# Score path reworked: row scores first, kept in SBUF by the Scalar engine, then spread by transposes, with the surrounding PE order rearranged

A Trainium2 kernel in raw Bass, reviewed for correctness before it was run.

## The reference

~~~python
import numpy as np
import jax
import jax.numpy as jnp
def _softmax(x, axis=-1):
    return jax.nn.softmax(x, axis=axis)
def _gelu(x):
    return jax.nn.gelu(x, approximate=True)
def _silu(x):
    return jax.nn.silu(x)
def _sigmoid(x):
    return jax.nn.sigmoid(x)
def _layernorm(x, axis=-1, eps=1e-05):
    m = jnp.mean(x, axis=axis, keepdims=True)
    v = jnp.var(x, axis=axis, keepdims=True)
    return (x - m) / jnp.sqrt(v + eps)
def _scatter_add(tgt, idx, src, axis=0):
    return tgt.at[idx].add(src)
def _segment_sum(src, seg, n):
    return jax.ops.segment_sum(src, seg, n)
kernel_name = 'mk_cond_resid_d4_seqx_r2_d25dea'
def setup_inputs(seed: int=0):
    np.random.seed(seed)
    _w = jnp.asarray
    def _rec_inputs():
        import jax
        import jax.numpy as jnp
        _rk = jax.random.key(seed)
        x = 0.5 + 0.2887 * jax.random.normal(jax.random.fold_in(_rk, 1), (8, 1024, 512), jnp.float32)
        _lenS = 1024 - jax.random.randint(jax.random.fold_in(_rk, 7), (8,), 0, max(1, 1024 // 4) + 1, jnp.int32)
        _lenS2 = 1024 - jax.random.randint(jax.random.fold_in(_rk, 8), (8,), 0, max(1, 1024 // 4) + 1, jnp.int32)
        condB_zX = jax.random.uniform(jax.random.fold_in(_rk, 11), (8,), jnp.float32, 0.0, 0.983423)
        condB_zY = jax.random.uniform(jax.random.fold_in(_rk, 12), (8,), jnp.float32, 0.0, 0.979075)
        condB_zR = jax.random.uniform(jax.random.fold_in(_rk, 13), (8,), jnp.float32, 0.0, 0.9968)
        itok_B_0_2 = jax.random.randint(jax.random.fold_in(_rk, 14), (8,), 0, 3, jnp.int32)
        itok_B_0_7 = jax.random.randint(jax.random.fold_in(_rk, 15), (8,), 0, 8, jnp.int32)
        itok_B_0_6 = jax.random.randint(jax.random.fold_in(_rk, 16), (8,), 0, 7, jnp.int32)
        return (x, condB_zX, condB_zY, condB_zR, itok_B_0_2, itok_B_0_7, itok_B_0_6)
    x, condB_zX, condB_zY, condB_zR, itok_B_0_2, itok_B_0_7, itok_B_0_6 = _rec_inputs()
    def _L0_cond_setup():
        import jax, jax.numpy as jnp
        import numpy as np
        key = jax.random.key(seed)
        k1, k2, k3, k4 = jax.random.split(key, 4)
        B, H, W = (64, 512, 512)
        return {'y': jax.random.uniform(k1, (B, H, W), dtype=jnp.float32), 'zX': jax.random.uniform(k2, (B, 1), dtype=jnp.float32), 'zY': jax.random.uniform(k3, (B, 1), dtype=jnp.float32), 'zR': jax.random.uniform(k4, (B, 1), dtype=jnp.float32), 'dx': 1, 'dy': 1}
    _L0_cond_all = _L0_cond_setup()
    _L0_cond_in = {k: v for k, v in _L0_cond_all.items() if k in ()}
    del _L0_cond_all
    def _L1_cond_setup():
        import jax, jax.numpy as jnp
        import numpy as np
        NEG_INF = -1e+30
        key = jax.random.key(seed)
        k1, k2, k3, k4, k5 = jax.random.split(key, 5)
        B, S, D, A = (16, 512, 512, 128)
        hidden = jax.random.normal(k1, (B, S, D), dtype=jnp.float32)
        W1 = jax.random.normal(k2, (D, A), dtype=jnp.float32) / np.sqrt(D)
        b1 = jax.random.normal(k3, (A,), dtype=jnp.float32) * 0.01
        v = jax.random.normal(k4, (A,), dtype=jnp.float32) / np.sqrt(A)
        prompt_type_ids = jax.random.randint(k5, (B,), 0, 3, dtype=jnp.int32)
        return {'hidden': hidden, 'W1': W1, 'b1': b1, 'v': v, 'prompt_type_ids': prompt_type_ids}
    _L1_cond_all = _L1_cond_setup()
    _L1_cond_in = {k: v for k, v in _L1_cond_all.items() if k in ('W1', 'b1', 'v')}
    del _L1_cond_all
    def _L2_cond_setup():
        import jax, jax.numpy as jnp
        import numpy as np
        S, O, H = (8, 512, 512)
        B, N = (32, 256)
        key = jax.random.key(seed)
        k1, k2, k3, k4 = jax.random.split(key, 4)
        x = jax.random.normal(k1, (B, N, H), dtype=jnp.float32)
        subject_id = jax.random.randint(k2, (B,), 0, S)
        wbound = jnp.sqrt(2.0 / 6.0) * jnp.sqrt(3.0 / H)
        weight = jax.random.uniform(k3, (S, O, H), minval=-wbound, maxval=wbound, dtype=jnp.float32)
        bbound = 1.0 / jnp.sqrt(H)
        bias = jax.random.uniform(k4, (S, O), minval=-bbound, maxval=bbound, dtype=jnp.float32)
        return {'x': x, 'subject_id': subject_id, 'weight': weight, 'bias': bias}
    _L2_cond_all = _L2_cond_setup()
    _L2_cond_in = {k: v for k, v in _L2_cond_all.items() if k in ('weight', 'bias')}
    del _L2_cond_all
    def _L3_cond_setup():
        import jax, jax.numpy as jnp
        import numpy as np
        N_PROFILES = 8
        HIDDEN = 512
        BOTTLENECK = 128
        EPS = 1e-05
        key = jax.random.key(seed)
        ks = jax.random.split(key, 8)
        B, S, H, K, P = (16, 1024, HIDDEN, BOTTLENECK, N_PROFILES)
        down_w = jax.random.normal(ks[0], (P, H, K), dtype=jnp.float32) * (1.0 / np.sqrt(H))
        down_b = jax.random.normal(ks[1], (P, K), dtype=jnp.float32) * 0.01
        up_w = jax.random.normal(ks[2], (P, K, H), dtype=jnp.float32) * (1.0 / np.sqrt(K))
        up_b = jax.random.normal(ks[3], (P, H), dtype=jnp.float32) * 0.01
        ln_g = jnp.ones((P, H), dtype=jnp.float32)
        ln_b = jnp.zeros((P, H), dtype=jnp.float32)
        hidden = jax.random.normal(ks[4], (B, S, H), dtype=jnp.float32)
        profile_ids = jax.random.randint(ks[5], (B,), 0, P)
        return {'hidden': hidden, 'profile_ids': profile_ids, 'down_w': down_w, 'down_b': down_b, 'up_w': up_w, 'up_b': up_b, 'ln_g': ln_g, 'ln_b': ln_b}
    _L3_cond_all = _L3_cond_setup()
    _L3_cond_in = {k: v for k, v in _L3_cond_all.items() if k in ('down_w', 'down_b', 'up_w', 'up_b', 'ln_g', 'ln_b')}
    del _L3_cond_all
    return {'x': x, 'condB_zX': condB_zX, 'condB_zY': condB_zY, 'condB_zR': condB_zR, 'itok_B_0_2': itok_B_0_2, 'itok_B_0_7': itok_B_0_7, 'itok_B_0_6': itok_B_0_6, 'L1_cond_W1': _L1_cond_in['W1'], 'L1_cond_b1': _L1_cond_in['b1'], 'L1_cond_v': _L1_cond_in['v'], 'L2_cond_weight': _L2_cond_in['weight'], 'L2_cond_bias': _L2_cond_in['bias'], 'L3_cond_down_w': _L3_cond_in['down_w'], 'L3_cond_down_b': _L3_cond_in['down_b'], 'L3_cond_up_w': _L3_cond_in['up_w'], 'L3_cond_up_b': _L3_cond_in['up_b'], 'L3_cond_ln_g': _L3_cond_in['ln_g'], 'L3_cond_ln_b': _L3_cond_in['ln_b']}
def reference(x, condB_zX, condB_zY, condB_zR, itok_B_0_2, itok_B_0_7, itok_B_0_6, L1_cond_W1, L1_cond_b1, L1_cond_v, L2_cond_weight, L2_cond_bias, L3_cond_down_w, L3_cond_down_b, L3_cond_up_w, L3_cond_up_b, L3_cond_ln_g, L3_cond_ln_b):
    import jax
    import jax.numpy as jnp
    def _L0_cond_ref(y, zX, zY, zR, dx, dy):
        import jax, jax.numpy as jnp
        import numpy as np
        yp_x = jnp.pad(y, ((0, 0), (0, 0), (1, 1)), mode='reflect')
        lap_x = (yp_x[:, :, :-2] - 2.0 * y + yp_x[:, :, 2:]) / (dx * dx)
        yp_y = jnp.pad(y, ((0, 0), (1, 1), (0, 0)), mode='reflect')
        lap_y = (yp_y[:, :-2, :] - 2.0 * y + yp_y[:, 2:, :]) / (dy * dy)
        du_dt = zX[:, :, None] * lap_x + zY[:, :, None] * lap_y + zR[:, :, None] * y * (1.0 - y)
        return du_dt
    def _L1_cond_ref(hidden, W1, b1, v, prompt_type_ids):
        import jax, jax.numpy as jnp
        import numpy as np
        NEG_INF = -1e+30
        B, S, D = hidden.shape
        attn_in = jnp.tanh(jnp.einsum('bsd,da->bsa', hidden, W1) + b1)
        scores = jnp.einsum('bsa,a->bs', attn_in, v)
        idx = jnp.arange(S)
        j = idx[:, None]
        l = idx[None, :]
        prefix_m = l <= j
        postfix_m = l >= j
        cloze_m = l != j
        pt = prompt_type_ids[:, None, None]
        mask = jnp.where(pt == 0, prefix_m[None], jnp.where(pt == 1, postfix_m[None], cloze_m[None]))
        masked_scores = jnp.where(mask, scores[:, None, :], NEG_INF)
        p = jax.nn.softmax(masked_scores, axis=-1)
        cnt = jnp.sum(mask, axis=-1).astype(hidden.dtype)
        pooled = jnp.einsum('bjl,bld->bjd', p, hidden) / cnt[..., None]
        return pooled
    def _L2_cond_ref(x, subject_id, weight, bias):
        import jax, jax.numpy as jnp
        import numpy as np
        S, O, H = (8, 512, 512)
        B, N = (32, 256)
        W = weight[subject_id]
        b = bias[subject_id]
        y = jnp.einsum('bnh,boh->bno', x, W) + b[:, None, :]
        return y
    def _L3_cond_ref(hidden, profile_ids, down_w, down_b, up_w, up_b, ln_g, ln_b):
        import jax, jax.numpy as jnp
        import numpy as np
        N_PROFILES = 8
        HIDDEN = 512
        BOTTLENECK = 128
        EPS = 1e-05
        Wd = down_w[profile_ids]
        bd = down_b[profile_ids][:, None]
        Wu = up_w[profile_ids]
        bu = up_b[profile_ids][:, None]
        g = ln_g[profile_ids][:, None]
        b = ln_b[profile_ids][:, None]
        z = jax.nn.relu(jnp.einsum('bsh,bhk->bsk', hidden, Wd) + bd)
        y = hidden + jnp.einsum('bsk,bkh->bsh', z, Wu) + bu
        mu = jnp.mean(y, axis=-1, keepdims=True)
        var = jnp.mean(jnp.square(y - mu), axis=-1, keepdims=True)
        return (y - mu) * jax.lax.rsqrt(var + EPS) * g + b
    x = x + _L0_cond_ref(x, condB_zX[:, None], condB_zY[:, None], condB_zR[:, None], 1, 1)
    x = x + _L1_cond_ref(x, L1_cond_W1, L1_cond_b1, L1_cond_v, itok_B_0_2)
    x = x + _L2_cond_ref(x, itok_B_0_7, L2_cond_weight, L2_cond_bias)
    x = x + _L3_cond_ref(x, itok_B_0_6, L3_cond_down_w, L3_cond_down_b, L3_cond_up_w, L3_cond_up_b, L3_cond_ln_g, L3_cond_ln_b)
    return x
_drawn_inputs = setup_inputs
def setup_inputs(seed=0):
    import zlib
    import numpy as np
    out = dict(_drawn_inputs(seed))
    spreads = {'L3_cond_ln_g': (1.0, 0.2), 'L3_cond_ln_b': (0.0, 0.1)}
    factors = {'L1_cond_W1': 8.0,
     'L1_cond_b1': 8.0,
     'L1_cond_v': 8.0,
     'L3_cond_down_b': 8.0,
     'L3_cond_up_b': 7.821}
    for name, (base, spread) in spreads.items():
        noise = np.random.default_rng([zlib.crc32(name.encode()), seed]).standard_normal(out[name].shape)
        drawn = base * np.exp(spread * noise) if base else spread * noise
        out[name] = jnp.asarray(drawn.astype(out[name].dtype))
    for name, factor in factors.items():
        out[name] = (out[name] * factor).astype(out[name].dtype)
    return out
~~~

## The kernel before

This version passed the check below.

Parts that the change does not touch are left out, as marked.

~~~python
from contextlib import ExitStack
import numpy as np
import concourse.bass as bass
from concourse import mybir
F32 = mybir.dt.float32
F32R = mybir.dt.float32r
I32 = mybir.dt.int32
ALU = mybir.AluOpType
ACT = mybir.ActivationFunctionType
AX = mybir.AxisListType
P = 128
BIG = -1.0e30
EPS = 1e-5
TABLE = 7
Z_X, Z_Y, CENTRE, MINUS_R, IS_PREFIX, IS_POSTFIX, IS_CLOZE = range(7)
def wait_past(eng, sem, count):
    if isinstance(count, int) and count <= 0:
        return
    eng.wait_ge(sem, count)
class Chain:
    def __init__(self, sem, per_batch):
        self.sem, self.per_batch, self.n = sem, per_batch, 0
    def start(self):
        assert self.n in (0, self.per_batch)
        self.n = 0
    def mark(self, ins):
        ins.then_inc(self.sem, 1)
        self.n += 1
    def wait(self, eng, batch):
        eng.wait_ge(self.sem, batch * self.per_batch + self.n)
def build(nc, x, condB_zX, condB_zY, condB_zR, itok_B_0_2, itok_B_0_7, itok_B_0_6,
          L1_W1, L1_b1, L1_v, L2_w, L2_b, L3_dw, L3_db, L3_uw, L3_ub, L3_g, L3_b, out):
    B, S, D = x.shape
    A = L1_W1.shape[1]
    NJ = S // P
    KD = D // P
    NC = NJ // 2
    NSUB, NPROF = L2_w.shape[0], L3_dw.shape[0]
    assert A == P and NJ == 8 and KD == 4
    HALF = S // 2
    NB = NJ * NJ
    MASK = P + NB + NJ
    YB, XB, OB = 3, 2, 4
    with ExitStack() as ctx:
        def sb(name, shape, dt=F32):
            return ctx.enter_context(nc.sbuf_tensor(name, shape, dt))
        def ps(name, cols):
            return ctx.enter_context(nc.psum_tensor(name, [P, cols], F32))
        def sem(name):
            return ctx.enter_context(nc.semaphore(name))
# ... lines 51 to 76 left out
        for q in range(2):
            with nc.sbuf_tensor(f"x1t{q}", [P, KD, S], F32) as a:
                x1t.append(a)
            x2l.append(sb(f"x2l{q}", [P, KD, S], F32R))
            with nc.sbuf_tensor(f"x1{q}", [P, KD, NJ, P], F32) as a:
# ... lines 82 to 115 left out
        NF = 5
        front_ps = ctx.enter_context(nc.psum_tensor("front_ps", [P, NF, 512], F32))
        pair_a = front_ps[:, 0:2, :].rearrange("p b n -> p (b n)")
        pair_b = front_ps[:, 2:4, :].rearrange("p b n -> p (b n)")
        cbank = front_ps[:, 4, :]
        hidden_ps = (cbank, pair_a[:, 0:512])
        row_ps = [ys[0][:, :], ys[1][:, :], ys[2][:, :], cbank, ys[0][:, :], ys[1][:, :], ys[2][:, :], ys[0][:, :]]
        W_PARTS = ((0, 1), (2,), (3,))
        w_ps = (pair_b, cbank, pair_a[:, 0:D])
        SN, ZG = cbank[:, 0:NJ], cbank[:, NJ:2 * NJ]
        BZ = pair_a[:, 512:513]
        GROUPS = ((0, 3), (3, 6), (6, 8))
        GROUP_BANK = ((0, 1, 2), (3, 4, 2))
        GROUP_ORDER = (2, 0, 1)
        NG = len(GROUPS)
        off = [0]
        def cols(n):
            off[0] += n
            return small[:, off[0] - n:off[0]]
        MI = cols(NJ)
        MDIAG, MCAR, M, NEGM = cols(NJ), cols(NJ), cols(NJ), cols(NJ)
        KM = cols(NB)
        ARG = cols(2 * NJ + NB)
        EX = cols(2 * NJ + NB)
        E_ROW, KAP, ALH = EX[:, 0:NJ], EX[:, NJ:NJ + NB], EX[:, NJ + NB:]
        ZD, CC, ZT, RZ, AL = cols(NJ), cols((KD + 1) * NJ), cols(NJ), cols(NJ), cols(NJ)
        ZT2 = cols(NJ)
        const_in = sem("const_in")
        scalars_in = sem("scalars_in")
        ends_made = sem("ends_made")
        edges_in = sem("edges_in")
        strip_made = sem("strip_made")
        beside_made = sem("beside_made")
        rows_summed = sem("rows_summed")
        rows_taken = sem("rows_taken")
        const_made = sem("const_made")
        table_made = sem("table_made")
        cur_ready = sem("cur_ready")
        wt_loaded = sem("wt_loaded")
        row_loaded = sem("row_loaded")
        up_loaded = sem("up_loaded")
        halo = sem("halo")
        c_done = sem("c_done")
        pool_a = sem("pool_a")
        scaled_rows = sem("scaled_rows")
        around = sem("around")
        own_done = sem("own_done")
        l0_done = sem("l0_done")
        xt_ps = sem("xt_ps")
        x1t_ready = sem("x1t_ready")
        h_ps = sem("h_ps")
        th_ready = sem("th_ready")
        sc_ps = sem("sc_ps")
        sn_ps = sem("sn_ps")
        sb_read = sem("sb_read")
        arg_ready = sem("arg_ready")
        ex_ready = sem("ex_ready")
        negm_ready = sem("negm_ready")
        p_exp = sem("p_exp")
        g_ps = sem("g_ps")
        cc_ready = sem("cc_ready")
        al_ready = sem("al_ready")
        pn_ready = sem("pn_ready")
        al_ps = sem("al_ps")
        pt_ps = sem("pt_ps")
        alb_ready = sem("alb_ready")
        pt_ready = sem("pt_ready")
        p_mm = sem("p_mm")
        x2s = sem("x2s")
        x2h_ready = sem("x2h_ready")
        x2l_ready = sem("x2l_ready")
        wn_ready = sem("wn_ready")
        v_ps = sem("v_ps")
        vh_ready = sem("vh_ready")
        vl_ready = sem("vl_ready")
# ... lines 191 to 225 left out
        CREDIT = NJ
        LAST, FIRST_LAST = B - 1, 2
        SEEDED = (3, 4, 5, 6)
        CONST_DMAS, SCALAR_DMAS, CONST_MADE = 3, 4, 3
        X_DMAS = [5] + [2] * (NC - 1)
        BELOW_DMAS = [1] * (NC - 1) + [4]
        def before(t, ring):
            return t - ring if t >= ring else max(u for u in range(NJ) if u % ring == t % ring) - NJ
        def half(h):
            return slice(h * HALF, (h + 1) * HALF)
        def blk(j):
            return slice(j * P, (j + 1) * P)
        def following(m):
# ... lines 239 to 248 left out
        def _(sp):
# ... lines 250 to 266 left out
            def load_constants():
                sp.dma_start(w1[:, :, :], L1_W1.rearrange("(k p) a -> p k a", p=P)).then_inc(const_in, 16)
                sp.dma_start(b1_col[:, :], col(L1_b1)).then_inc(const_in, 16)
                sp.dma_start(v_col[:, :], col(L1_v)).then_inc(const_in, 16)
            def load_x(n, c):
                r0, size = c * 2 * P, 2 * P
                wait_past(sp, l0_done, NC * (n - 1) + c + 1)
                def get(dst, lo, hi):
                    src = x[bass.ds(n, 1), lo:hi, :]
# ... lines 276 to 302 left out
            def load_linear(n):
# ... lines 304 to 311 left out
                sp.dma_start(b_col[:, :], L2_b[bass.ds(subject, 1), :].rearrange(
                    "s (k p) -> p (s k)", p=P), allow_slow_non_contiguous=True).then_inc(wt_loaded, 16)
                wait_past(sp, bz_ready, n)
                sp.dma_start(bd_col[:, :], L3_db[bass.ds(profile, 1), :].rearrange("s p -> p s")
# ... lines 316 to 356 left out
        def _(pool):
# ... lines 358 to 410 left out
            def left_and_right(m, c):
                pool.wait_ge(halo, NC * m + c + 1)
                wait_past(pool, l0_done, NC * m + c - 1)
                pool.tensor_tensor(xd[:, c % 2, :, :], xn[:, c, :, 0:D], xn[:, c, :, 2:D + 2],
                                   ALU.add).then_inc(pool_a, 1)
# ... lines 416 to 420 left out
            def bias_rest(n, q):
# ... lines 422 to 424 left out
                pool.tensor_tensor(rest, rows[P // 2:P, :], rest.bitcast(F32),
                                   ALU.subtract).then_inc(bias_ready, 1)
                pool.wait_ge(bias_ready, n + 1)
            def root(b, t):
# ... lines 429 to 437 left out
            def rest_up(n, q):
                pool.wait_ge(wuh_ready, n + 1)
                pool.tensor_tensor(wul[:, q, :], wu[:, :], wuh[:, q, :].bitcast(F32),
                                   ALU.subtract).then_inc(wul_ready, 1)
            def rest_x2(n, q, k):
                pool.wait_ge(x2h_ready, KD * n + k + 1)
                pool.wait_ge(x2s, NG * (KD * n + k + 1))
                pool.tensor_tensor(x2l[q][:, k, :], x2f[:, k % 2, :], x2h[q][:, k, :].bitcast(F32),
                                   ALU.subtract).then_inc(x2l_ready, 1)
            def second_program(n, m, q):
                add_below(m, 0)
# ... lines 449 to 526 left out
        def _(pe):
            mm = pe.matmul
            def split_product(dst, parts, first, last):
                for q, (lhs, rhs) in enumerate(parts):
                    ins = mm(dst, lhs, rhs, start=first and q == 0, stop=last and q == len(parts) - 1,
                             skip_group_check=True)
                return ins
            def transpose_x1(n, q, c):
                pe.wait_ge(l0_done, NC * n + c + 1)
                wait_past(pe, *((wtl_ready, 3 * n - 2), (wtl_ready, 3 * n), (x1t_ready, NC * n + 1),
                                (x1t_ready, NC * n + 2))[c])
                pair = (pair_b, pair_a)[c % 2]
                for k in range(KD):
                    for j in range(2):
                        ins = pe.transpose(pair[:, k * 2 * P + j * P:k * 2 * P + (j + 1) * P],
                                           x1[q][:, k, 2 * c + j, :], ident[:, :])
                ins.then_inc(xt_ps, 1)
            def sum_rows(t):
                pe.wait_ge(x_loaded[t // 2], 16)
                if t >= 4:
                    pe.wait_ge(rows_taken, (1, 2, 3, 5)[t - 4])
                mm(row_ps[t], beside, xn[:, t // 2, t % 2, 1:D + 1], start=True, stop=False, skip_group_check=True)
                if t == 0:
                    pe.wait_ge(ends_made, 1)
                    pe.wait_ge(edges_in, 64)
                mm(row_ps[t], ends[:, t, :], edges, start=False, stop=True, skip_group_check=True
                   ).then_inc(rows_summed, 1)
            def score_hidden(n, q, h):
                pe.wait_ge(x1t_ready, NC * n + 2 * h + 2)
                if h == 0:
                    wait_past(pe, x2s, KD * NG * n)
                    wait_past(pe, wtl_ready, 3 * n - 1)
                for k in range(KD):
                    ins = mm(hidden_ps[h], w1[:, k, :], x1t[q][:, k, half(h)],
                             start=k == 0, stop=k == KD - 1)
                ins.then_inc(h_ps, 1)
            def spread_scores(n, h):
                pe.wait_ge(th_ready, 2 * n + h + 1)
                pe.wait_ge(x1t_ready, NC * n + 3)
                mm(pair_b[:, half(h)], v_col[:, 0:1].to_broadcast([P, P]), th[:, half(h)], start=True, stop=True
                   ).then_inc(sc_ps, 1)
            def scores_by_row(n):
                pe.wait_ge(th_ready, 2 * n + 2)
                for j in range(NJ):
                    ins = mm(SN[:, j:j + 1], th[:, blk(j)], v_col[:, :], start=True, stop=True)
                ins.then_inc(sn_ps, 1)
            def down_through_w(n):
                pe.wait_ge(wn_ready, n + 1)
                pe.wait_ge(th_ready, 2 * n + 2)
                for hb in range(KD):
                    for ob in range(KD):
                        ins = mm(pair_a[:, blk(hb)], wn[:, ob, blk(hb)], wd[:, ob, :],
                                 start=ob == 0, stop=ob == KD - 1)
                ins.then_inc(v_ps, 1)
            def down_bias(n):
                pe.wait_ge(wn_ready, n + 1)
                for ob in range(KD):
                    ins = mm(BZ, wd[:, ob, :], b_col[:, ob:ob + 1], start=ob == 0, stop=ob == KD - 1)
                ins.then_inc(bz_ps, 1)
            def block_sums(n):
                pe.wait_ge(ex_ready, n + 1)
                mm(ZG, ones[:, :], E_ROW, start=True, stop=True).then_inc(g_ps, 1)
            def transpose_w(n, part):
                if part == 0:
                    pe.wait_ge(x2s, KD * NG * (n + 1))
                for hb in W_PARTS[part]:
                    if hb == 3:
                        pe.wait_ge(zf_ready, 4 * n + 2)
                    for ob in range(KD):
                        ins = pe.transpose(w_ps[part][:, (hb - W_PARTS[part][0]) * D + ob * P:
                                                      (hb - W_PARTS[part][0]) * D + (ob + 1) * P],
                                           wn[:, ob, blk(hb)], ident[:, :])
                ins.then_inc(wt_ps, 1)
            def transpose_p(n, h):
# ... lines 601 to 603 left out
                for j in range(4 * h, 4 * h + 4):
                    ins = pe.transpose(pair_a[:, blk(j)], pn[:, blk(j)], ident[:, :])
                ins.then_inc(pt_ps, 1)
            def transpose_alpha(n):
# ... lines 608 to 629 left out
            def adapter_down(n, q):
                pe.wait_ge(x2s, KD * NG * n + 3 * NG)
                pe.wait_ge(vl_ready, n + 1)
                for h, ks in ((0, (0, 1, 2)), (1, (0, 1, 2)), (0, (3,)), (1, (3,))):
# ... lines 634 to 639 left out
                    if k == KD - 1:
                        ins.then_inc(z_ps, 1)
            def linear(b, q, t):
                y = ys[t % YB]
                if t == 0:
# ... lines 645 to 676 left out
            def program(b, n, m, q):
                if n is None and m is None:
                    adapter_up(b, 1 - q, 3)
                    linear(b, 1 - q, 4)
                    linear(b, 1 - q, 5)
                    adapter_up(b, 1 - q, 4)
                    linear(b, 1 - q, 6)
                    adapter_up(b, 1 - q, 5)
                    adapter_up(b, 1 - q, 6)
                    linear(b, 1 - q, 7)
                    adapter_up(b, 1 - q, 7)
                    return
                if n is None and b is None:
                    pe.wait_ge(dve_setup, 1)
                    for _ in range(3):
                        mm(cbank, rows[:, 0:P], rows[:, :], start=True, stop=True)
                    pe.wait_ge(beside_made, 1)
                    for t in range(6):
                        sum_rows(t)
                    pe.wait_ge(const_made, 1)
                    transpose_x1(m, 1 - q, 0)
                    sum_rows(6)
                    transpose_x1(m, 1 - q, 1)
                    sum_rows(7)
                    transpose_x1(m, 1 - q, 2)
                    pe.wait_ge(const_in, 16 * CONST_DMAS)
                    pe.wait_ge(rows_taken, 4)
                    score_hidden(m, 1 - q, 0)
                    transpose_x1(m, 1 - q, 3)
                    score_hidden(m, 1 - q, 1)
                    spread_scores(m, 0)
                    down_bias(m)
                    spread_scores(m, 1)
                    scores_by_row(m)
                    down_through_w(m)
                    pe.wait_ge(const_made, CONST_MADE)
                    block_sums(m)
                    transpose_p(m, 0)
                    return
                if n is not None:
                    transpose_alpha(n)
                    transpose_p(n, 1)
                if b is not None:
                    adapter_up(b, 1 - q, 3)
                if n is not None:
                    pool_blocks(n, q, 0, (0,))
                    pool_blocks(n, q, 0, (1,))
                    pool_blocks(n, q, 0, (2,))
                if b is not None:
                    linear(b, 1 - q, 4)
                if n is not None:
                    pool_blocks(n, q, 1, (0, 1))
# ... lines 729 to 734 left out
                if b is not None:
                    linear(b, 1 - q, 5)
                if n is not None:
                    pool_blocks(n, q, 3, (0, 1))
                    pool_blocks(n, q, 3, (2,))
                if b is not None:
                    linear(b, 1 - q, 6)
                    adapter_up(b, 1 - q, 5)
                    linear(b, 1 - q, 7)
                    adapter_up(b, 1 - q, 6)
                if n is not None:
# ... lines 746 to 752 left out
                if n is not None:
                    spread_bias(n, q)
                    transpose_w(n, 2)
                    linear(n, q, 0)
                if m is not None:
                    transpose_x1(m, 1 - q, 1)
                if n is not None:
                    linear(n, q, 1)
                if m is not None:
                    transpose_x1(m, 1 - q, 2)
                    score_hidden(m, 1 - q, 0)
                if n is not None:
                    adapter_up(n, q, 0)
                if m is not None:
                    transpose_x1(m, 1 - q, 3)
                    spread_scores(m, 0)
                if n is not None:
                    adapter_up(n, q, 1)
                if m is not None:
                    score_hidden(m, 1 - q, 1)
                    down_bias(m)
                    spread_scores(m, 1)
                    scores_by_row(m)
                    down_through_w(m)
                    block_sums(m)
                if n is not None:
                    linear(n, q, 2)
                    linear(n, q, 3)
                    adapter_up(n, q, 2)
                if m is not None:
                    transpose_p(m, 0)
            run(pe, program)
        @block.scalar
        def _(act):
            def copy(dst, src):
                return act.activation(dst, src, ACT.Identity)
            def reflect(m, c):
                act.wait_ge(x_loaded[c], 16 * X_DMAS[c] * m + 16)
                copy(xn[:, c, :, 0:D + 2:D + 1], xn[:, c, :, 2:D:D - 3]).then_inc(halo, 1)
            def scale_rows(m, c):
                act.wait_ge(cur_ready, m + 1)
                act.wait_ge(below_added[c], 16 * BELOW_DMAS[c] * m)
# ... lines 795 to 806 left out
            def centre(m, c):
                act.wait_ge(around, NC * (m - 1) + c + 1)
                act.activation(xd[:, c % 2, :, :], xn[:, c, :, 1:D + 1], ACT.Identity,
                               bias=cur[:, CENTRE:CENTRE + 1], scale=cur[:, MINUS_R:MINUS_R + 1]
                               ).then_inc(c_done, 1)
            def keep_x1t(n, q, c):
                act.wait_ge(xt_ps, NC * n + c + 1)
                wait_past(act, y_ps, NJ * (n - 2) + 2 * c + 2)
                pair = (pair_b, pair_a)[c % 2]
                copy(x1t[q][:, :, c * 2 * P:(c + 1) * 2 * P],
                     pair[:, :].rearrange("p (k q) -> p k q", k=KD)).then_inc(x1t_ready, 1)
            def hidden(n, h):
                wait_past(act, p_mm, KD * n)
                act.wait_ge(h_ps, 2 * n + h + 1)
                act.activation(th[:, half(h)], hidden_ps[h], ACT.Tanh,
                               bias=b1_col[:, 0:1]).then_inc(th_ready, 1)
            def small_exps(n):
                act.wait_ge(arg_ready, n + 1)
                wait_past(act, g_ps, n)
                act.activation(EX, ARG, ACT.Exp).then_inc(ex_ready, 1)
            def row_exps(n):
                act.wait_ge(negm_ready, n + 1)
                for j in range(NJ):
                    ins = act.activation(pn[:, blk(j)], pn[:, blk(j)], ACT.Exp, bias=NEGM[:, j:j + 1],
                                         accum_out=ZD[:, j:j + 1])
                ins.then_inc(p_exp, 1)
            def round_v(n):
                act.wait_ge(v_ps, n + 1)
                wait_past(act, z_ps, 2 * n)
                copy(vh[:, :, :], pair_a[:, 0:KD * P].rearrange("p (k q) -> p k q", k=KD)
                     ).then_inc(vh_ready, 1)
            def round_w(n, part):
                lo, hi = W_PARTS[part][0], W_PARTS[part][-1] + 1
                act.wait_ge(wt_ps, 3 * n + part + 1)
                wait_past(act, y_ps, NJ * n)
                copy(wth[:, lo:hi, :], w_ps[part].rearrange("p (k q) -> p k q", k=hi - lo)
                     ).then_inc(wth_ready, 1)
            def round_up(n, q):
                act.wait_ge(up_loaded, 16 * n + 16)
                wait_past(act, y_free, NJ * (n - 1) + CREDIT)
                copy(wuh[:, q, :], wu[:, :]).then_inc(wuh_ready, 1)
            def round_bias(n, q):
                act.wait_ge(row_loaded, 96 * n + 96)
                wait_past(act, y_free, NJ * (n - 1) + CREDIT)
                copy(bias[:, q, :], rows[:, :]).then_inc(bias_h, 1)
            def keep_p(n, h):
                act.wait_ge(pt_ps, 2 * n + h + 1)
# ... lines 854 to 857 left out
            def keep_alpha(n):
                act.wait_ge(al_ps, n + 1)
                wait_past(act, x2s, KD * NG * n)
                copy(alb[:, :], pair_b[:, :]).then_inc(alb_ready, 1)
            def round_x2(n, q, k):
                act.wait_ge(x2s, NG * (KD * n + k + 1))
                copy(x2h[q][:, k, :], x2f[:, k % 2, :]).then_inc(x2h_ready, 1)
            def adapter_relu(n, h):
                act.wait_ge(bz_ready, n + 1)
# ... lines 867 to 872 left out
            def keep_bias(n):
                act.wait_ge(bias_ps, n + 1)
                copy(bias_all[:, :], ys[2][:, :]).then_inc(bias_kept, 1)
            def seed(b, t):
                act.wait_ge(y_free, NJ * b + before(t, YB) + 1 + CREDIT)
                copy(ys[t % YB][:, :], bias_all[:, :]).then_inc(y_seeded, 1)
            def keep_x3(b, t):
                act.wait_ge(y_ps, NJ * b + t + 1)
                act.wait_ge(base_stored[t % XB], 16 * (NJ // XB * b + t // XB) + 16)
                copy(x3[:, t % XB, :], ys[t % YB][:, :]).then_inc(x3_ready, 1)
            def scale(b, t):
                o = o_sb[:, t % OB, :]
# ... lines 885 to 891 left out
            def keep_last_x3(t):
# ... lines 893 to 895 left out
                else:
                    act.wait_ge(base_stored[t % XB], 16 * (NJ // XB * LAST + t // XB) + 16)
                copy(x3[:, t % XB, :], ys[t % YB][:, :]).then_inc(x3_ready, 1)
            def store_last(t):
                act.wait_ge(last_sum, t - FIRST_LAST + 1)
                act.dma_start(out[LAST:LAST + 1, blk(t), :].rearrange("b p d -> p (b d)"),
                              o_sb[:, t % OB, :]).then_inc(last_stored[t % OB], 16)
            def second_program(n, m, e, q):
# ... lines 904 to 928 left out
                scale_rows(m, 3)
                centre(m, 2)
                keep_x1t(m, 1 - q, 1)
                keep_bias(n)
                keep_x3(n, 0)
                store_base(n, 0)
                centre(m, 3)
                keep_x3(n, 1)
                store_base(n, 1)
                keep_x1t(m, 1 - q, 2)
                hidden(m, 0)
                reflect(e, 0)
                reflect(e, 1)
                keep_x1t(m, 1 - q, 3)
                scale_rows(e, 0)
                round_up(m, 1 - q)
                centre(e, 0)
                hidden(m, 1)
                scale(n, 0)
                seed(n, 3)
                round_bias(m, 1 - q)
            def program(b, n, m, q):
                if n is None and m is None:
                    keep_last_x3(2)
                    seed(b, 4)
                    keep_last_x3(3)
                    scale(b, 1)
                    seed(b, 5)
                    keep_last_x3(4)
                    seed(b, 6)
                    store_last(2)
                    for t in range(5, NJ):
                        keep_last_x3(t)
                        store_last(t - 2)
# ... lines 963 to 965 left out
                if n is None and b is None:
# ... lines 967 to 970 left out
                    first_centre(1)
                    reflect(m, 2)
                    scale_sides(1)
                    reflect(m, 3)
                    first_centre(2)
                    scale_sides(2)
                    keep_x1t(m, 1 - q, 0)
                    scale_sides(3)
                    first_centre(3)
                    keep_x1t(m, 1 - q, 1)
                    keep_x1t(m, 1 - q, 2)
                    hidden(m, 0)
                    keep_x1t(m, 1 - q, 3)
                    round_up(m, 1 - q)
                    hidden(m, 1)
                    round_bias(m, 1 - q)
                    return
                e = following(m)
                if b is None:
                    second_program(n, m, e, q)
                    return
                small_exps(n)
                row_exps(n)
                round_v(n)
                keep_x3(b, 2)
                store_base(b, 2)
                if m is not None:
                    scale_rows(m, 1)
                keep_x3(b, 3)
                store_base(b, 3)
                seed(b, 4)
# ... lines 1002 to 1048 left out
                store_base(n, 0)
                keep_x3(n, 1)
                store_base(n, 1)
                if e is not None:
                    reflect(e, 0)
                    reflect(e, 1)
                if m is not None:
                    keep_x1t(m, 1 - q, 2)
                if m is not None:
                    hidden(m, 0)
                if m is not None:
                    keep_x1t(m, 1 - q, 3)
                if e is not None:
                    scale_rows(e, 0)
                if m is not None:
                    round_up(m, 1 - q)
                if e is not None:
                    centre(e, 0)
                if m is not None:
                    hidden(m, 1)
                scale(n, 0)
                seed(n, 3)
                if m is not None:
                    round_bias(m, 1 - q)
            run(act, program)
            for q in range(OB):
                direct = len([t for t in range(FIRST_LAST, NJ) if t % OB == q])
                act.wait_ge(stored[q], 16 * (B * NJ // OB - direct) + 16)
                act.wait_ge(last_stored[q], 16 * direct)
        @block.vector
        def _(dve):
            opening = Chain(dve_opening, 3)
            front = Chain(dve_front, 21)
            back = Chain(dve_back, NJ)
            def by_j(a):
                return a.rearrange("p (a b) -> p a b", b=NJ)
            def make_table():
# ... lines 1086 to 1113 left out
                link(dve.tensor_scalar(cloze, table[:, IS_PREFIX, :], -1.0, 1.0, ALU.mult, ALU.add))
                dve.tensor_tensor(cloze, cloze, table[:, IS_POSTFIX, :], ALU.subtract).then_inc(table_made, 1)
                dve.wait_ge(table_made, 1)
            def take_scalars(n):
                opening.start()
                wait_past(dve, c_done, NC * n)
                wait_past(dve, dve_opening, opening.per_batch * n)
                dve.tensor_copy(cur[:, :], table[:, :, bass.ds(n, 1)].rearrange("p a b -> p (a b)")
# ... lines 1122 to 1131 left out
            def add_around(m, c):
                dve.wait_ge(scaled_rows, NC * m + c + 1)
                dve.wait_ge(pool_a, NC * m + c + 1)
                dve.scalar_tensor_tensor(out=xu[:, c, :, :], in0=xd[:, c % 2, :, :], scalar=cur[:, Z_X:Z_X + 1],
                                         in1=xu[:, c, :, :], op0=ALU.mult, op1=ALU.add
# ... lines 1137 to 1156 left out
            def times_x(m, c):
                dve.wait_ge(c_done, NC * m + c + 1)
                dve.tensor_tensor(xd[:, c % 2, :, :], xd[:, c % 2, :, :], xn[:, c, :, 1:D + 1],
                                  ALU.mult).then_inc(own_done, 1)
            def diffuse(m, q, c):
                dve.wait_ge(own_done, NC * m + c + 1)
                wait_past(dve, y_ps, NJ * (m - 2) + 2 * c + 2)
                dve.tensor_tensor(x1[q][:, :, 2 * c:2 * c + 2, :].rearrange("p k j i -> p j k i"),
# ... lines 1165 to 1167 left out
            def add_identity(n):
                dve.wait_ge(wt_loaded, 64 * n + 64)
                diagonal = wn[:, :, :].rearrange("p k h -> p (k h)")
                for k in range(KD):
                    d = diagonal[:, k * (D + P):k * (D + P) + P]
                    ins = dve.tensor_tensor(d, d, ident[:, :], ALU.add)
                ins.then_inc(wn_ready, 1)
            def mask_scores(n, h):
                if h == 0:
                    dve.wait_ge(dve_opening, opening.per_batch * n + opening.per_batch)
                wait_past(dve, pt_ps, 2 * n)
                spread = pair_b[:, half(h)].rearrange("p (j l) -> p j l", l=P)
                own_mask = mask[:, 0:P].rearrange("p (o l) -> p o l", o=1).to_broadcast([P, NJ // 2, P])
                dve.wait_ge(sc_ps, 2 * n + h + 1)
                if h == 0:
                    front.start()
                front.mark(dve.tensor_tensor(pn[:, half(h)].rearrange("p (j l) -> p j l", l=P),
                                             spread, own_mask, ALU.add))
                dve.tensor_reduce(MI[:, 4 * h:4 * h + 4], spread, AX.X, ALU.max).then_inc(sb_read, 1)
            def maxima(n):
                front.wait(dve, n)
                front.mark(dve.tensor_reduce(MDIAG, pn[:, :].rearrange("p (j l) -> p j l", l=P),
                                             AX.X, ALU.max))
                dve.wait_ge(sb_read, 2 * n + 2)
                mi_all = MI.rearrange("p (o i) -> p o i", o=1).to_broadcast([P, NJ, NJ])
                front.mark(dve.tensor_tensor(by_j(KM), by_j(mask[:, P:P + NB]), mi_all, ALU.add))
                front.wait(dve, n)
                front.mark(dve.tensor_reduce(MCAR, by_j(KM), AX.X, ALU.max))
                dve.wait_ge(sn_ps, n + 1)
                front.mark(dve.tensor_tensor(ARG[:, 0:NJ], SN, MI, ALU.subtract))
                front.wait(dve, n)
                front.mark(dve.tensor_tensor(M, MDIAG, MCAR, ALU.max))
                mcar_all = MCAR.rearrange("p (j o) -> p j o", o=1).to_broadcast([P, NJ, NJ])
                front.mark(dve.tensor_tensor(by_j(ARG[:, NJ:NJ + NB]), by_j(KM), mcar_all, ALU.subtract))
                front.wait(dve, n)
                wait_past(dve, p_exp, n)
                dve.tensor_scalar(NEGM, M, -1.0, None, ALU.mult).then_inc(negm_ready, 1)
                dve.tensor_tensor(ARG[:, NJ + NB:], MCAR, M, ALU.subtract).then_inc(arg_ready, 1)
            def rest_v(n):
                dve.wait_ge(vh_ready, n + 1)
                dve.tensor_tensor(vl[:, :, :], pair_a[:, 0:KD * P].rearrange("p (k q) -> p k q", k=KD),
                                  vh[:, :, :].bitcast(F32), ALU.subtract).then_inc(vl_ready, 1)
            def block_weights(n):
                dve.wait_ge(g_ps, n + 1)
                dve.wait_ge(ex_ready, n + 1)
                front.mark(dve.tensor_tensor(prod[:, 0, :, :], ZG.rearrange("p (o i) -> p o i", o=1
                                             ).to_broadcast([P, NJ, NJ]), by_j(KAP), ALU.mult))
                front.wait(dve, n)
                dve.tensor_reduce(CC[:, 0:NJ], prod[:, 0, :, :], AX.X, ALU.add).then_inc(cc_ready, 1)
            def row_weights(n):
                dve.wait_ge(cc_ready, n + 1)
                front.mark(dve.tensor_tensor(ZT, ALH, CC[:, 0:NJ], ALU.mult))
                dve.wait_ge(p_exp, n + 1)
                front.wait(dve, n)
                front.mark(dve.tensor_tensor(ZT2, ZT, ZD, ALU.add))
                front.wait(dve, n)
                front.mark(dve.tensor_tensor(ZT, ZT2, mask[:, P + NB:MASK], ALU.mult))
                front.wait(dve, n)
                front.mark(dve.reciprocal(RZ, ZT))
                front.wait(dve, n)
                wait_past(dve, al_ps, n)
                dve.tensor_tensor(AL, ALH, RZ, ALU.mult).then_inc(al_ready, 1)
# ... lines 1230 to 1239 left out
            def rest_w(n, part):
                lo, hi = W_PARTS[part][0], W_PARTS[part][-1] + 1
                dve.wait_ge(wth_ready, 3 * n + part + 1)
                dve.tensor_tensor(wtl[:, lo:hi, :], w_ps[part].rearrange("p (k q) -> p k q", k=hi - lo),
                                  wth[:, lo:hi, :].bitcast(F32), ALU.subtract).then_inc(wtl_ready, 1)
            def carry_products(n, k):
                dve.wait_ge(p_mm, KD * n + k + 1)
# ... lines 1247 to 1254 left out
            def carry_sums(n, k):
                front.wait(dve, n)
                front.mark(dve.tensor_reduce(carry(k), prod[:, k % 2, :, :], AX.X, ALU.add))
            def add_carry(n, k, g):
                if g == GROUP_ORDER[0]:
                    wait_past(dve, x2h_ready, KD * n + k - 1)
                    wait_past(dve, x2l_ready, KD * n + k - 1)
                    if k == 0:
                        dve.wait_ge(alb_ready, n + 1)
                        wait_past(dve, zl_ready, 2 * n)
                    front.wait(dve, n)
                j0, j1 = GROUPS[g]
                for j in range(j0, j1):
# ... lines 1268 to 1272 left out
            def rest_z(n, h):
                dve.wait_ge(zf_ready, 4 * n + 2 * h + 2)
                dve.tensor_tensor(zl[:, half(h)], zf[:, half(h)], zh[:, half(h)].bitcast(F32),
                                  ALU.subtract).then_inc(zl_ready, 1)
            def moments(b, t):
                r = t % OB
# ... lines 1279 to 1291 left out
            def subtract_mean(b, q, t):
                dve.wait_ge(g_loaded, 16 * b + 16)
                dve.scalar_tensor_tensor(out=o_sb[:, t % OB, :], in0=ys[t % YB][:, :],
                                         scalar=mv[:, t % OB, 0:1], in1=g_row[:, q, :],
                                         op0=ALU.subtract, op1=ALU.mult).then_inc(y_free, 1)
            def sum_last(t):
                dve.wait_ge(rstd_ready, NJ * LAST + t + 1)
# ... lines 1299 to 1468 left out
_INS = ["x", "condB_zX", "condB_zY", "condB_zR", "itok_B_0_2", "itok_B_0_7", "itok_B_0_6",
        "L1_cond_W1", "L1_cond_b1", "L1_cond_v", "L2_cond_weight", "L2_cond_bias", "L3_cond_down_w",
        "L3_cond_down_b", "L3_cond_up_w", "L3_cond_up_b", "L3_cond_ln_g", "L3_cond_ln_b"]
def kernel(**inputs):
# ... lines 1473 to 1476 left out
    for name in _INS:
        a = np.ascontiguousarray(inputs[name])
        arrays[f"in_{name}"] = a
        args.append(nc.dram_tensor(f"in_{name}", a.shape, mybir.dt.from_np(a.dtype),
                                   kind="ExternalInput").ap())
    out = nc.dram_tensor("out_0", inputs["x"].shape, F32, kind="ExternalOutput").ap()
# ... lines 1483 to 1485 left out
~~~

## The change

The scores `th·v` used to be computed twice on the PE: once spread over all partitions with a broadcast `v_col`, and once by row into `SN`. The new version computes only the row form, four blocks per half. The Scalar engine copies each half to SBUF as `SNS`, and `spread_scores` builds the spread form by transposing a broadcast column of `SNS`. `down_through_w`, `linear(n, q, 2)` and `block_sums` are reordered so that the PE has work while the copies run, and `SNS` reuses the last eight columns of `CC`.

~~~diff
--- before.py
+++ after.py
@@ -139,8 +139,9 @@
         EX = cols(2 * NJ + NB)
         E_ROW, KAP, ALH = EX[:, 0:NJ], EX[:, NJ:NJ + NB], EX[:, NJ + NB:]
         ZD, CC, ZT, RZ, AL = cols(NJ), cols((KD + 1) * NJ), cols(NJ), cols(NJ), cols(NJ)
         ZT2 = cols(NJ)
+        SNS = CC[:, KD * NJ:(KD + 1) * NJ]
         const_in = sem("const_in")
         scalars_in = sem("scalars_in")
         ends_made = sem("ends_made")
         edges_in = sem("edges_in")
@@ -166,8 +167,9 @@
         h_ps = sem("h_ps")
         th_ready = sem("th_ready")
         sc_ps = sem("sc_ps")
         sn_ps = sem("sn_ps")
+        sn_kept = sem("sn_kept")
         sb_read = sem("sb_read")
         arg_ready = sem("arg_ready")
         ex_ready = sem("ex_ready")
         negm_ready = sem("negm_ready")
@@ -559,26 +561,28 @@
                 for k in range(KD):
                     ins = mm(hidden_ps[h], w1[:, k, :], x1t[q][:, k, half(h)],
                              start=k == 0, stop=k == KD - 1)
                 ins.then_inc(h_ps, 1)
-            def spread_scores(n, h):
+            def scores_by_row(n, h):
                 pe.wait_ge(th_ready, 2 * n + h + 1)
-                pe.wait_ge(x1t_ready, NC * n + 3)
-                mm(pair_b[:, half(h)], v_col[:, 0:1].to_broadcast([P, P]), th[:, half(h)], start=True, stop=True
-                   ).then_inc(sc_ps, 1)
-            def scores_by_row(n):
-                pe.wait_ge(th_ready, 2 * n + 2)
-                for j in range(NJ):
+                for j in range(4 * h, 4 * h + 4):
                     ins = mm(SN[:, j:j + 1], th[:, blk(j)], v_col[:, :], start=True, stop=True)
                 ins.then_inc(sn_ps, 1)
-            def down_through_w(n):
+            def spread_scores(n, h):
+                pe.wait_ge(sn_kept, 2 * n + h + 1)
+                pe.wait_ge(x1t_ready, NC * n + 3)
+                for j in range(4 * h, 4 * h + 4):
+                    ins = pe.transpose(pair_b[:, blk(j)], SNS[:, j:j + 1].to_broadcast([P, P]), ident[:, :])
+                ins.then_inc(sc_ps, 1)
+            def down_through_w(n, hbs):
                 pe.wait_ge(wn_ready, n + 1)
                 pe.wait_ge(th_ready, 2 * n + 2)
-                for hb in range(KD):
+                for hb in hbs:
                     for ob in range(KD):
                         ins = mm(pair_a[:, blk(hb)], wn[:, ob, blk(hb)], wd[:, ob, :],
                                  start=ob == 0, stop=ob == KD - 1)
-                ins.then_inc(v_ps, 1)
+                if KD - 1 in hbs:
+                    ins.then_inc(v_ps, 1)
             def down_bias(n):
                 pe.wait_ge(wn_ready, n + 1)
                 for ob in range(KD):
                     ins = mm(BZ, wd[:, ob, :], b_col[:, ob:ob + 1], start=ob == 0, stop=ob == KD - 1)
@@ -703,13 +707,14 @@
                     pe.wait_ge(rows_taken, 4)
                     score_hidden(m, 1 - q, 0)
                     transpose_x1(m, 1 - q, 3)
                     score_hidden(m, 1 - q, 1)
+                    scores_by_row(m, 0)
+                    scores_by_row(m, 1)
+                    down_bias(m)
                     spread_scores(m, 0)
-                    down_bias(m)
                     spread_scores(m, 1)
-                    scores_by_row(m)
-                    down_through_w(m)
+                    down_through_w(m, range(KD))
                     pe.wait_ge(const_made, CONST_MADE)
                     block_sums(m)
                     transpose_p(m, 0)
                     return
@@ -764,20 +769,24 @@
                 if n is not None:
                     adapter_up(n, q, 0)
                 if m is not None:
                     transpose_x1(m, 1 - q, 3)
-                    spread_scores(m, 0)
+                    scores_by_row(m, 0)
                 if n is not None:
                     adapter_up(n, q, 1)
                 if m is not None:
+                    spread_scores(m, 0)
                     score_hidden(m, 1 - q, 1)
                     down_bias(m)
+                    scores_by_row(m, 1)
+                    down_through_w(m, (0,))
                     spread_scores(m, 1)
-                    scores_by_row(m)
-                    down_through_w(m)
+                    down_through_w(m, (1, 2, 3))
+                if n is not None:
+                    linear(n, q, 2)
+                if m is not None:
                     block_sums(m)
                 if n is not None:
-                    linear(n, q, 2)
                     linear(n, q, 3)
                     adapter_up(n, q, 2)
                 if m is not None:
                     transpose_p(m, 0)
@@ -819,8 +828,12 @@
                 wait_past(act, p_mm, KD * n)
                 act.wait_ge(h_ps, 2 * n + h + 1)
                 act.activation(th[:, half(h)], hidden_ps[h], ACT.Tanh,
                                bias=b1_col[:, 0:1]).then_inc(th_ready, 1)
+            def keep_scores(n, h):
+                act.wait_ge(sn_ps, 2 * n + h + 1)
+                wait_past(act, sc_ps, 2 * n)
+                copy(SNS[:, 4 * h:4 * h + 4], SN[:, 4 * h:4 * h + 4]).then_inc(sn_kept, 1)
             def small_exps(n):
                 act.wait_ge(arg_ready, n + 1)
                 wait_past(act, g_ps, n)
                 act.activation(EX, ARG, ACT.Exp).then_inc(ex_ready, 1)
@@ -940,11 +953,13 @@
                 reflect(e, 0)
                 reflect(e, 1)
                 keep_x1t(m, 1 - q, 3)
                 scale_rows(e, 0)
+                keep_scores(m, 0)
                 round_up(m, 1 - q)
                 centre(e, 0)
                 hidden(m, 1)
+                keep_scores(m, 1)
                 scale(n, 0)
                 seed(n, 3)
                 round_bias(m, 1 - q)
             def program(b, n, m, q):
@@ -982,8 +997,10 @@
                     hidden(m, 0)
                     keep_x1t(m, 1 - q, 3)
                     round_up(m, 1 - q)
                     hidden(m, 1)
+                    keep_scores(m, 0)
+                    keep_scores(m, 1)
                     round_bias(m, 1 - q)
                     return
                 e = following(m)
                 if b is None:
@@ -1060,13 +1077,15 @@
                     keep_x1t(m, 1 - q, 3)
                 if e is not None:
                     scale_rows(e, 0)
                 if m is not None:
+                    keep_scores(m, 0)
                     round_up(m, 1 - q)
                 if e is not None:
                     centre(e, 0)
                 if m is not None:
                     hidden(m, 1)
+                    keep_scores(m, 1)
                 scale(n, 0)
                 seed(n, 3)
                 if m is not None:
                     round_bias(m, 1 - q)
@@ -1192,10 +1211,10 @@
                 mi_all = MI.rearrange("p (o i) -> p o i", o=1).to_broadcast([P, NJ, NJ])
                 front.mark(dve.tensor_tensor(by_j(KM), by_j(mask[:, P:P + NB]), mi_all, ALU.add))
                 front.wait(dve, n)
                 front.mark(dve.tensor_reduce(MCAR, by_j(KM), AX.X, ALU.max))
-                dve.wait_ge(sn_ps, n + 1)
-                front.mark(dve.tensor_tensor(ARG[:, 0:NJ], SN, MI, ALU.subtract))
+                dve.wait_ge(sn_kept, 2 * n + 2)
+                front.mark(dve.tensor_tensor(ARG[:, 0:NJ], SNS, MI, ALU.subtract))
                 front.wait(dve, n)
                 front.mark(dve.tensor_tensor(M, MDIAG, MCAR, ALU.max))
                 mcar_all = MCAR.rearrange("p (j o) -> p j o", o=1).to_broadcast([P, NJ, NJ])
                 front.mark(dve.tensor_tensor(by_j(ARG[:, NJ:NJ + NB]), by_j(KM), mcar_all, ALU.subtract))
~~~

## The check

The check is the build for the chip, then a run in the instruction-level simulator with its race detector on. The run must end, and the outputs must be finite and agree with the reference within bounds. The ways it can end:

A. it passes
B. a data race: two accesses to the same memory (SBUF, PSUM or DRAM) that nothing orders, a PSUM bank conflict among them
C. a semaphore race: a wait that different increments can meet, or an increment or clear that is not ordered with a wait and can change what the wait sees
D. deadlock or hang: instructions wait on each other for ever, whether the build finds the cycle, the simulator stops, or the run times out
E. NaN or inf turns up in an output or on the way
F. wrong values: finite, but they differ from the reference by more than the check allows
G. a read of memory that was never written or still holds another tile's data, or an access out of bounds
H. the build refuses the kernel: no space, an operand or instruction that the hardware rules do not allow, or a check of the builder such as low-precision accumulation
I. the chip stops the program with an error

## The review, before the run

**Values.** `SNS[:, j:j+1].to_broadcast([P, P])` as the transpose input gives `out[m, i] = SNS[i, j]` for every `m`, which is the layout `mask_scores` expects. A step-0 `[P, P]` operand was already used as the stationary side with `v_col`. The visible fp32 transposes use the same `ident`. `ARG[:, 0:NJ]` now subtracts `MI` from the same numbers that were spread, so numerics do not get worse.

**SNS over CC.** `CC` has `(KD + 1) * NJ` columns and `block_weights` uses the first `NJ`. The last eight therefore appear to be `carry(3)`.
- Old carry against the new `SNS` write: `score_hidden` waits for `x2s` at `KD * NG * n`. That reaches `keep_scores` through `h_ps`, `th_ready` and `sn_ps`.
- `SNS` reads against the new carry write: the DVE has passed `sc_ps` at 2n+2 in `mask_scores`, and its own read in `maxima` is marked on `front`. Safe.
- Re-use by the next batch: `wait_past(act, sc_ps, 2 * n)` covers the PE reads. Safe.

**Counts.** `sn_ps`, `sn_kept` and `sc_ps` each rise by two per batch. The visible waits are 2n+h+1, 2n+2 or 2n. `front` keeps its mark count, and `v_ps` still rises once because only one call contains `KD - 1`. Each of `sn_ps` and `sn_kept` has one incrementing engine.

**pair_b and pair_a.** The halves of `pair_b` are separate banks, and `x1t_ready` at NC·n+3 still guards them. `down_through_w` still waits for `th_ready` at 2n+2 before it overwrites `hidden_ps[1]`. The two `down_through_w` pieces close their own accumulation groups.

**Deadlock.** `spread_scores(m, 0)` now also needs `scale_rows(e, 0)`, which precedes `keep_scores(m, 0)` on the Scalar engine and waits for `cur_ready`. If the DVE placed `take_scalars(e)` between the two `mask_scores` calls, this would be a cycle. That order is not shown. The old code already required it before `mask_scores(m, 1)`, so a small chance stays.

**cbank.** This bank holds `hidden_ps[0]`, then `SN` in columns 0–7 and `ZG` in columns 8–15. The Trainium skill's PSUM page says that two engines on the same bank and quadrant collide even at disjoint columns, reads included, so ordering must be per bank.

- Steady trips: `keep_scores(m, 0)` reads columns 0–3. `scores_by_row(m, 1)` writes columns 4–7 only after the PE has passed `spread_scores(m, 0)`, which waits for `sn_kept` at 2m+1. `keep_scores(m, 0)` also precedes `hidden(m, 1)` on the Scalar engine. Ordered.
- `ZG`: `block_sums` waits for `ex_ready`, which follows `arg_ready`, which follows `sn_kept` at 2n+2. Ordered.
- First trip (`n is None and b is None`): the PE issues `scores_by_row(m, 0)` and `scores_by_row(m, 1)` back to back, before any `sn_kept` wait. The Scalar engine runs `hidden(m, 1)`, then `keep_scores(m, 0)`, then `keep_scores(m, 1)`.

With m = 0, `scores_by_row(0, 1)` waits only for `th_ready` ≥ 2, which `hidden(0, 1)` supplies. `keep_scores(0, 0)` waits only for `sn_ps` ≥ 1, which the first half supplies. Once `hidden(0, 1)` and the first four matmuls are done, both are released. The PE then writes `SN[:, 4:8]` while the Scalar engine reads `SN[:, 0:4]`, in one 2 KiB bank on all partitions.

Neither waits for the other, and the overlap in time is close to certain. Had the first copy waited for `sn_ps` ≥ 2, or had `spread_scores(m, 0)` stood between the two halves as in the steady trips, it would be ordered. The columns are disjoint, so a checker that looks only at bytes would stay silent and the values would be right.

The place that deserves the least trust is the first trip's pair of `scores_by_row` calls against `keep_scores(m, 0)`.

Chances: A 0.21, B 0.64, C 0.02, D 0.06, E 0.01, F 0.02, G 0.01, H 0.02, I 0.01.

Forecast: B.

## The result

The version failed with a data race.

~~~text
PsumBankConflict: PSUM bank conflict (core 0): Activation READ(front_ps) and the earlier PE WRITE(front_ps) both use PSUM bank 7, partitions 0-31, and nothing orders them: the earlier instruction is PE instruction #67 and engine Activation is only synchronized with PE instructions through #63. Two engines may not access one 2048-byte PSUM bank within the same 32-partition quadrant at the same time, reads included and whether or not their bytes overlap (here partitions 0-127 on PE and 0-127 on Activation): the bank is one single-ported RAM per partition and the hardware does not arbitrate. On trn2 the NEFF runs to completion and NRT reports TRAINIUM_NC_ERROR_TYPE_PSUM_COLLISION (NRT_EXEC_COMPLETED_WITH_ERR, code 1004), a colliding read can return corrupted data and a colliding Activation or DVE write is mostly dropped; measured for every pairing of a PE write, an Activation read or write and a DVE read or write in one block, clean across quadrants and across banks. Order the two with a semaphore wait, or put them on different banks. (neuron-cc's scheduler fences such pairs, in a pass concourse does not run; Tile serializes the accesses to each PSUM bank.)
Prior Instruction I-1866 :  PE Matmult out=[dt.float32@front_ps_set+2055:[[2560, 128], [1, 1]]] in=[dt.float32@v_col_set:[[1, 128], [1, 1]], dt.float32@th_pt_set+896:[[1032, 128], [1, 128]]] start_tensor_calc=True stop_tensor_calc=True tile_size=(128, 128) tile_position=(0, 0)  update:S[sn_ps]++1
Current Instruction I-4839 : ACT Activation wait:S[sn_ps]>=1 out=[dt.float32@small_set+304:[[344, 128], [1, 4]]] in=[dt.float32@front_ps_set+2048:[[2560, 128], [1, 4]], 0, 1, 0] func=ActivationFunctionType.Identity  update:S[sn_kept]++1
~~~

## The repair

A later version passed the same check. Against the failing version:

~~~diff
--- before.py
+++ after.py
@@ -558,18 +558,20 @@
                 if h == 0:
                     wait_past(pe, x2s, KD * NG * n)
                     wait_past(pe, wtl_ready, 3 * n - 1)
                 for k in range(KD):
                     ins = mm(hidden_ps[h], w1[:, k, :], x1t[q][:, k, half(h)],
                              start=k == 0, stop=k == KD - 1)
                 ins.then_inc(h_ps, 1)
             def scores_by_row(n, h):
                 pe.wait_ge(th_ready, 2 * n + h + 1)
+                if h == 1:
+                    pe.wait_ge(sn_kept, 2 * n + 1)
                 for j in range(4 * h, 4 * h + 4):
                     ins = mm(SN[:, j:j + 1], th[:, blk(j)], v_col[:, :], start=True, stop=True)
                 ins.then_inc(sn_ps, 1)
             def spread_scores(n, h):
                 pe.wait_ge(sn_kept, 2 * n + h + 1)
                 pe.wait_ge(x1t_ready, NC * n + 3)
                 for j in range(4 * h, 4 * h + 4):
                     ins = pe.transpose(pair_b[:, blk(j)], SNS[:, j:j + 1].to_broadcast([P, P]), ident[:, :])
                 ins.then_inc(sc_ps, 1)
~~~

## Why

**The fault.** `SN` is columns 0 to 7 of `cbank`, which is `front_ps[:, 4, :]`, one 2 KiB bank. The change fills it in two halves. `scores_by_row(n, h)` writes four columns and increments `sn_ps`; `keep_scores(n, h)` waits for that count and copies the four columns to `SNS`.

The prologue branch, `if n is None and b is None:`, issues the halves back to back on the PE:

`scores_by_row(m, 0)`
`scores_by_row(m, 1)`

The second call waited only for `th_ready` at `2 * n + h + 1`. On the Scalar engine the order is `hidden(m, 1)`, `keep_scores(m, 0)`, `keep_scores(m, 1)`, and the first copy waits only for `sn_ps` at `2 * n + h + 1`.

With n = 0 that count is 1, and the first four matmuls supply it. So the copy of columns 0–3 is ordered after half 0 and has no order against half 1.

**How the message comes about.**
- The Scalar instruction is `wait:S[sn_ps]>=1` with input `front_ps_set+2048` and four elements. The offset 2048 is 4 × 512, the start of `cbank`, so this is `keep_scores` with n = 0 and h = 0.
- The PE instruction writes `front_ps_set+2055`, column 7, from `th_pt_set+896`, which is block 7 (896 = 7 × 128). It is the last matmul of `scores_by_row` with h = 1.
- The Scalar engine is synchronized "through #63" and the writer is #67. The four matmuls #64 to #67 are exactly the second half.

The columns are disjoint, but both accesses use PSUM bank 7 in the same quadrants with nothing to order them, and that is what the checker refuses.

The older code had no such window. All eight columns were written before a single `sn_ps` increment, and the reader, `dve.wait_ge(sn_ps, n + 1)`, waited for all of them.

**The repair.** These lines in `scores_by_row` remove the fault:

`if h == 1:`
`pe.wait_ge(sn_kept, 2 * n + 1)`

`keep_scores(n, 0)` raises `sn_kept` to 2n+1 when its copy completes. The PE therefore cannot write columns 4–7 until the Scalar engine has finished reading columns 0–3. This is a real ordering between reader and writer, so it cures the fault.

It closes no cycle in the prologue. `score_hidden(m, 1)` and `scores_by_row(m, 0)` come earlier on the PE, and they supply `h_ps` for `hidden(m, 1)` and `sn_ps` for the copy.

In the other trips the wait adds nothing. There `spread_scores(m, 0)` stands between the two halves and already waits for `sn_kept` at the same count. Every other line of the repair's diff is unchanged context.

Two other repairs would also give an order, both not run: issuing `spread_scores(m, 0)` before `scores_by_row(m, 1)` in the prologue, or letting the first copy wait for both halves in the prologue alone. In the steady trips that second wait would hang: `keep_scores(m, 0)` stands before `hidden(m, 1)` on the Scalar engine, and `scores_by_row(m, 1)` needs `hidden(m, 1)`.

**Not settled.** The failing run shows only this conflict. That the later trips are ordered follows from the code, and the repaired version's pass agrees with it. How long the two accesses would overlap in time is not shown.

## On a chip

Yes, if the copy and the second half's matmuls meet in time: the Trainium skill's PSUM page says that the hardware does not arbitrate a bank within a quadrant, that the run ends with status 1004, and that colliding reads mostly get wrong data, less of it for smaller footprints, which here would be scores of the first batch. The tool message also names code 1004 and says that a colliding read can return corrupted data. Whether the short accesses really overlap there was not run.

## The review in hindsight

The review named the failing pair. The deciding step was to compare the two programs: in the steady trips `spread_scores(m, 0)` separates the halves, while in the first trip both `scores_by_row` calls come "before any `sn_kept` wait". It then checked each side's only wait with m = 0, `th_ready` ≥ 2 and `sn_ps` ≥ 1, and treated the bank rather than the columns as the unit that needs ordering.

One claim goes further than its support: "the overlap in time is close to certain". Nothing shown times the four one-column matmuls against the start of the copy, and the message calls the PE write the earlier access. The forecast did not need the claim, since a missing order is enough for the checker.

## What to carry to other kernels

When one completion signal over a PSUM bank is split into two so that a reader can start early, the writes of the second part and another engine's read of the first need an order between them, here a wait by the writer on the reader, even where the columns are disjoint. The Trainium skill's PSUM page makes bank and quadrant the unit to guard, reads included. Check the order in every program that calls the helper: a steady loop may be ordered by a call that happens to stand between the halves, while a prologue with another sequence is not. A wait inside the helper reaches every caller, and each caller then has to be checked for a cycle.
